# A change to a kernel

A Trainium2 kernel in Tile for eight cores. Each change is traced through the code before it is run; then its result is given, and at the end why.

## The inputs

From the reference program:

~~~python
kernel_name = 'mk_xattn_ffn_d1_seqx_r4_1e1269'
~~~

The reference program's inputs, by name, type and shape, before any split over the cores:

~~~text
x: bfloat16 [4, 512, 512]
ctx_512: bfloat16 [4, 512, 128]
L0_xattn_W0: bfloat16 [8, 128, 64]
L0_xattn_a_self0: bfloat16 [8, 64]
L0_xattn_a_neigh0: bfloat16 [8, 64]
L0_xattn_b0: bfloat16 [8, 64]
L0_xattn_W1: bfloat16 [8, 512, 64]
L0_xattn_a_self1: bfloat16 [8, 64]
L0_xattn_a_neigh1: bfloat16 [8, 64]
L0_xattn_b1: bfloat16 [8, 64]
L0_ffn_gate_up_proj: bfloat16 [4, 512, 1024]
L0_ffn_down_proj: bfloat16 [4, 512, 512]
~~~

## The kernel

This version passes the check below.

~~~python
from concourse import bass, mybir
from concourse.libnrt import (
    TRN2_NUM_CORES_PER_NODE,
    PhysicalAddress,
    get_dma_mask_from_physical,
    logical_to_physical_core_id,
)
from concourse.masks import make_identity
BF = mybir.dt.bfloat16
F32 = mybir.dt.float32
ALU = mybir.AluOpType
ACTF = mybir.ActivationFunctionType
ENG = mybir.EngineType
H = 8
O = 64
MASKV = -10000000000.0
def input_shard_spec():
    pair = ("core_a", "core_b")
    return {"x": (pair, "hbm", None), "ctx_512": (pair, None, None)}
def _route(arm, dst_rank):
    logical = arm.logical
    target = logical - logical % 8 + dst_rank
    phys = logical_to_physical_core_id(target, arm.node_id_4, trn_type="TRN2")
    mask = get_dma_mask_from_physical(arm.pa.phys, phys)
    return PhysicalAddress.from_phys(phys), mask
def kernel(tc, ins, outs):
    nc = tc.nc
    PE, ACT, DVE, POOL, SP = nc.tensor, nc.scalar, nc.vector, nc.gpsimd, nc.sync
    ins = {k: v[tuple(slice(None) for _ in v.shape)] for k, v in ins.items()}
    x, ctx, out = ins["x"], ins["ctx_512"], outs[0]
    out = out[tuple(slice(None) for _ in out.shape)]
    with (
        tc.sbuf_pool(name="const", bufs=1) as cp,
        tc.sbuf_pool(name="work", bufs=2) as wp,
        tc.psum_pool(name="big", bufs=4) as pb,
        tc.psum_pool(name="tp", bufs=2) as pt,
        tc.psum_pool(name="acc", bufs=2) as pa,
    ):
        hT = cp.tile([128, 2, 4, 128], BF, name="hT")
        hTm = cp.tile([128, 2, 4, 128], BF, name="hTm")
        gath = cp.tile([128, 8, 2, 512], BF, name="gath")
        with tc.collective(
            replica_groups=[list(range(8))], shared_outs=[hTm[:], gath[:]], sems=5
        ) as cc, tc.manual_schedule(
            engines={ENG.PE, ENG.Activation, ENG.DVE, ENG.Pool}
        ):
            ident = cp.tile([128, 128], BF, name="ident")
            make_identity(nc, ident[:])
            W0 = cp.tile([128, H, O], BF, name="W0")
            ACT.dma_start(W0[:], ins["L0_xattn_W0"].rearrange("h f o -> f h o"))
            hf = SP.snap(SP.partition_id() % 2)
            own, oth = hf * 256, 256 - hf * 256
            ctx_sb = cp.tile([128, 4, 128], BF, name="ctx_sb")
            for k, off in ((0, own), (1, oth)):
                SP.dma_start(
                    ctx_sb[64 * k : 64 * k + 64, :, :],
                    ctx[0, bass.ds(off, 256), :].rearrange("(g q) f -> g q f", q=4),
                )
            a_nat = [cp.tile([16, 2, O], BF, name="a_nat%d" % l) for l in range(2)]
            def load_a(l):
                for k, nm in enumerate(("a_self", "a_neigh")):
                    POOL.dma_start(a_nat[l][8 * k : 8 * k + 8, 0, :], ins["L0_xattn_%s%d" % (nm, l)])
            load_a(0)
            xm = cp.tile([128, 2, 2, 256], BF, name="xm")
            x_nat = cp.tile([128, 2, 512], BF, name="x_nat")
            xv = x[0].rearrange("(g b e) c -> e g b c", b=2, e=2)
            for k, off in ((0, own), (1, oth)):
                SP.dma_start(xm[:, :, k, :], xv[:, :, :, bass.ds(off, 256)])
            warm = cp.tile([128, 1], F32, name="warm")
            ACT.activation(warm[:], nc.const_aps.tensor(0.0, [128, 1], F32), ACTF.Exp)
            brow = cp.tile([128, 2, 512], BF, name="brow")
            DVE.memset(brow[:], 0.0)
            for l in range(2):
                SP.dma_start(
                    brow[0:1, l, :], ins["L0_xattn_b%d" % l].rearrange("h o -> (h o)").unsqueeze(0)
                )
            W1 = cp.tile([128, 4, H, O], BF, name="W1")
            for kc in range(4):
                SP.dma_start(
                    W1[:, kc],
                    ins["L0_xattn_W1"][:, 128 * kc : 128 * kc + 128, :].rearrange("h f o -> f h o"),
                )
            for e2 in range(2):
                SP.dma_start(x_nat[64 * e2 : 64 * e2 + 64, :, :], xv[e2])
            Wgu = cp.tile([128, 4, 4, 1024], BF, name="Wgu")
            Wd = cp.tile([128, 4, 4, 512], BF, name="Wd")
            for e in range(4):
                SP.dma_start(
                    Wgu[:, e], ins["L0_ffn_gate_up_proj"][e].rearrange("(k p) d -> p k d", p=128)
                )
                SP.dma_start(
                    Wd[:, e], ins["L0_ffn_down_proj"][e].rearrange("(k p) d -> p k d", p=128)
                )
            wa0 = cp.tile([128, 128], BF, name="wa0")
            POOL.memset(wa0[:], 0.0)
            pm = cp.tile([128, 4], F32, name="pm")
            POOL.memset(pm[:], 0.0)
            for lo, c, val in ((32, 0, 0.2), (0, 1, 1.0), (0, 2, 0.2), (32, 3, 1.0)):
                POOL.memset(pm[lo : lo + 8, c : c + 1], val)
            amask = cp.tile([128, 4, 2, 8], BF, name="amask")
            POOL.memset(amask[:], 0.0)
            for h2 in range(2):
                for c in range(4):
                    POOL.memset(amask[64 * h2 : 64 * h2 + 64, c, :, 2 * c + h2], 1.0)
            mhalf = cp.tile([128, 2], F32, name="mhalf")
            POOL.memset(mhalf[:], -0.5)
            feat = [cp.tile([128, 4, H, O + 1], BF, name="feat%d" % l) for l in range(2)]
            POOL.memset(feat[0][:, :, :, O : O + 1], 1.0)
            load_a(1)
            wa1 = cp.tile([128, 4, 128], BF, name="wa1")
            POOL.memset(wa1[:], 0.0)
            POOL.memset(feat[1][:, :, :, O : O + 1], 1.0)
            dmask = cp.tile([128, 8], BF, name="dmask")
            DVE.tensor_tensor(dmask[:], ident[:, 0:8], ident[:, 32:40], op=ALU.add)
            first = ident[:, 0:1].to_broadcast([128, 128])
            def wt(W, evac):
                WT_ps = pt.tile([128, 4, 128], BF, name="WT_ps", tag="tp")
                for c in range(4):
                    PE.transpose(
                        WT_ps[:, c, :], W[:, 2 * c : 2 * c + 2, :].rearrange("p h o -> p (h o)"), ident[:]
                    )
                WT = wp.tile([128, 4, 128], BF, name="WT")
                evac(WT[:], WT_ps[:])
                return WT
            def times_a(WT, l, wa, evac):
                wa_ps = pt.tile([128, 16], F32, name="wa_ps", tag="tp")
                for c in range(4):
                    PE.matmul(wa_ps[:], WT[:, c, :], A[l][:, c, :], start=c == 0, stop=c == 3)
                evac(
                    wa[:, 0:64].rearrange("p (s k) -> p s k", s=2)[:, :, 0:8],
                    wa_ps[:].rearrange("p (s k) -> p s k", s=2),
                )
            def rstd_of(mv, name):
                rstd = cp.tile([128, 1], F32, name=name + "_rstd")
                ve = cp.tile([128, 1], F32, name=name + "_ve")
                DVE.tensor_scalar(ve[:], mv[:, 1:2], 1e-5, None, op0=ALU.add)
                POOL.tensor_tensor(rstd[:], ve[:], mhalf[:, 0:1], op=ALU.pow)
                return rstd
            M = cp.tile([128, 2, 512], F32, name="M")
            def mask_stats(b):
                st = wp.tile([128, 6], F32, name="ln1_st")
                mv = wp.tile([128, 2], F32, name="ln1_mv")
                DVE.bn_stats(st[:], xm[:, b].rearrange("p k c -> p (k c)"))
                DVE.bn_aggr(mv[:], st[:])
                return mv, rstd_of(mv, "ln1_%d" % b)
            def mask(b, mv, rstd, eng):
                ma = wp.tile([128, 1], F32, name="ma")
                mb = wp.tile([128, 1], F32, name="mb")
                DVE.tensor_scalar(ma[:], rstd[:], -MASKV, None, op0=ALU.mult)
                DVE.scalar_tensor_tensor(mb[:], mv[:, 0:1], -1.0, ma[:], op0=ALU.mult, op1=ALU.mult)
                DVE.tensor_scalar(mb[:], mb[:], MASKV, None, op0=ALU.add)
                for k in range(2):
                    eng.tensor_scalar(
                        M[:, b, 256 * k : 256 * k + 256].rearrange("p (q g) -> p g q", q=4),
                        xm[:, b, k, :].rearrange("p (g q) -> p g q", q=4),
                        ma[:], mb[:], op0=ALU.mult, op1=ALU.add,
                    )
            def project(l, jc, pieces, pool=pt, tag="tp"):
                f_ps = pool.tile([128, 512], F32, name="f_ps", tag=tag)
                for k, (wgt, mv) in enumerate(pieces):
                    PE.matmul(f_ps[:], wgt, mv, start=k == 0, stop=False)
                PE.matmul(f_ps[:], first, brow[:, l, :], start=False, stop=True)
                ACT.copy(feat[l][:, jc, :, 0:O], f_ps[:].rearrange("p (h o) -> p h o", h=H))
            rhs = [cp.tile([128, 512], BF, name="rhs%d" % l) for l in range(2)]
            lhs = [cp.tile([128, 2, H, 128], BF, name="lhs%d" % l) for l in range(2)]
            sb = [cp.tile([128, 2, 128], BF, name="sb%d" % l) for l in range(2)]
            def make_rhs(l, c0, r_ps, eng=DVE):
                n = r_ps.shape[-1]
                dst = rhs[l][:, c0 : c0 + n]
                if eng is ACT:
                    ACT.activation(dst, r_ps, ACTF.Identity, bias=pm[:, 1:2], scale=pm[:, 0:1])
                else:
                    DVE.tensor_scalar(dst, r_ps, pm[:, 0:1], pm[:, 1:2], op0=ALU.mult, op1=ALU.add)
            def make_sb(l, b, r_ps, eng=DVE):
                if eng is ACT:
                    ACT.activation(
                        sb[l][:, b, :], r_ps, ACTF.Identity, bias=pm[:, 3:4], scale=pm[:, 2:3]
                    )
                else:
                    DVE.tensor_scalar(
                        sb[l][:, b, :], r_ps, pm[:, 2:3], pm[:, 3:4], op0=ALU.mult, op1=ALU.add
                    )
            def make_lhs(l, b, h0, h1, eng):
                eng.tensor_tensor(
                    lhs[l][:, b, h0:h1, :],
                    sb[l][:, b, :].unsqueeze(1).to_broadcast([128, h1 - h0, 128]),
                    dmask[:, h0:h1].unsqueeze(2).to_broadcast([128, h1 - h0, 128]),
                    op=ALU.mult,
                )
            class Attention:
                def __init__(self, l, out):
                    self.l, self.out = l, out
                    self.zt, self.Rt, self.pt_, self.ot = {}, {}, {}, {}
                    self.pTs, self.pTp, self.vx = {}, {}, {}
                def z(self, i, k):
                    b, hp = divmod(i, 4)
                    z_ps = self.zt[i, k] = pb.tile([128, 512], F32, name="z_ps", tag="big")
                    PE.matmul(
                        z_ps[:], lhs[self.l][:, b, 2 * hp + k, :], rhs[self.l][:], start=True, stop=True
                    )
                def relu(self, i, k):
                    R = self.Rt[i, k] = wp.tile([128, 512], BF, name="R", bufs=4)
                    ACT.activation(R[:], self.zt[i, k][:], ACTF.Relu, scale=4.0)
                def add(self, i, k):
                    PE.matmul(
                        self.zt[i, k][:], ident[:], self.Rt[i, k][:],
                        start=False, stop=True, skip_group_check=True,
                    )
                def soft(self, i, k):
                    ne = wp.tile([128, 512], F32, name="ne", bufs=4)
                    nm = wp.tile([128, 1], F32, name="nm", bufs=6)
                    DVE.tensor_tensor_reduce(
                        ne[:], self.zt[i, k][:], M[:, i // 4, :], scale=-1.0, scalar=3.0e38,
                        op0=ALU.add, op1=ALU.min, accum_out=nm[:],
                    )
                    p = self.pt_[i, k] = wp.tile([128, 512], BF, name="p", bufs=4)
                    ACT.activation(p[:], ne[:], ACTF.Exp, bias=nm[:], scale=-1.0)
                def trans(self, i, k):
                    if k == 0:
                        self.pTp[i] = pt.tile([128, 2, 4, 128], BF, name="pT_ps", tag="tp")
                        self.pTs[i] = wp.tile([128, 2, 4, 128], BF, name="pT", bufs=2)
                    for jc in range(4):
                        PE.transpose(
                            self.pTp[i][:, k, jc, :], self.pt_[i, k][:, 128 * jc : 128 * jc + 128], ident[:]
                        )
                def evac(self, i, ks=slice(0, 2)):
                    DVE.tensor_copy(self.pTs[i][:, ks], self.pTp[i][:, ks])
                def mul(self, i, k):
                    if k == 0 and (i >= 6 or i % 2 == 0):
                        o_ps = pa.tile([128, 4, O + 1], F32, name="o_ps", tag="acc")
                        self.ot[i] = o_ps[:, 0:2]
                        if i < 6:
                            self.ot[i, "pair"] = o_ps
                            self.ot[i + 1] = o_ps[:, 2:4]
                    pT = self.pTs[i, k] if i == 7 else self.pTs[i][:, k]
                    for jc in range(4):
                        PE.matmul(
                            self.ot[i][:, k, :], pT[:, jc, :],
                            feat[self.l][:, jc, 2 * (i % 4) + k, :], start=jc == 0, stop=jc == 3,
                        )
                def norm(self, i, n):
                    o = self.ot[i, "pair"] if n == 2 else self.ot[i]
                    rinv = wp.tile([128, 4], F32, name="rinv")[:, 0 : 2 * n]
                    v = wp.tile([128, 4, O], F32, name="v")[:, 0 : 2 * n]
                    ex = wp.tile([128, 4, O], F32, name="ex")[:, 0 : 2 * n]
                    DVE.reciprocal(rinv, o[:, :, O])
                    DVE.tensor_tensor(
                        v, o[:, :, 0:O], rinv.unsqueeze(2).to_broadcast([128, 2 * n, O]), op=ALU.mult
                    )
                    self.vx[i] = (v, ex)
                def expo(self, i):
                    v, ex = self.vx[i]
                    ACT.activation(ex, v, ACTF.Exp)
                def elu(self, i, n):
                    v, ex = self.vx[i]
                    self.out(i // 4, slice(2 * (i % 4), 2 * (i % 4) + 2 * n), v, ex)
                def start(self):
                    for k in range(2):
                        self.z(0, k)
                        self.relu(0, k)
                    for k in range(2):
                        self.z(1, k)
                    for k in range(2):
                        self.add(0, k)
                def step(self, i, fill=lambda where: None):
                    ahead = i + 1 < 8
                    if ahead and i > 0:
                        self.relu(i + 1, 0)
                    self.soft(i, 0)
                    fill("a")
                    if ahead:
                        if i == 0:
                            self.relu(i + 1, 0)
                        self.relu(i + 1, 1)
                    self.soft(i, 1)
                    if i >= 1:
                        self.trans(i - 1, 1)
                    if i >= 2:
                        self.mul(i - 2, 0)
                        self.mul(i - 2, 1)
                    if i + 2 < 8:
                        self.z(i + 2, 0)
                    if ahead:
                        self.add(i + 1, 0)
                    if i >= 1:
                        self.evac(i - 1)
                    if i >= 3 and i % 2 == 1:
                        self.norm(i - 3, 2)
                        self.expo(i - 3)
                    if i >= 4 and i % 2 == 0:
                        self.elu(i - 4, 2)
                    fill("b")
                    if i < 7:
                        self.trans(i, 0)
                    if i + 2 < 8:
                        self.z(i + 2, 1)
                    if ahead:
                        self.add(i + 1, 1)
                    fill("c")
                def last(self, fill=lambda: None):
                    self.soft(7, 0)
                    self.soft(7, 1)
                    self.trans(6, 1)
                    self.mul(5, 0)
                    self.mul(5, 1)
                    self.evac(6)
                    fill()
                    for k in range(2):
                        t7 = pt.tile([128, 4, 128], BF, name="pT_ps7", tag="tp")
                        s7 = self.pTs[7, k] = wp.tile([128, 4, 128], BF, name="pT7")
                        for jc in range(4):
                            PE.transpose(
                                t7[:, jc, :], self.pt_[7, k][:, 128 * jc : 128 * jc + 128], ident[:]
                            )
                        if k == 0:
                            DVE.tensor_copy(s7[:], t7[:])
                            self.norm(4, 2)
                            self.mul(6, 0)
                            self.mul(6, 1)
                        else:
                            ACT.copy(s7[:], t7[:])
                    self.mul(7, 0)
                    self.mul(7, 1)
                    self.expo(4)
                def rest(self, fill=lambda: None):
                    self.norm(6, 1)
                    self.expo(6)
                    self.elu(4, 2)
                    self.norm(7, 1)
                    self.expo(7)
                    self.elu(6, 1)
                    fill()
                    self.elu(7, 1)
            zero = cp.tile([128, 512], BF, name="zero")
            DVE.memset(zero[:], 0.0)
            def heat(n, pool=pb, tag="big"):
                h_ps = pool.tile([128, 512], F32, name="h_ps", tag=tag)
                for _ in range(n):
                    PE.matmul(h_ps[:], zero[:, 0:128], zero[:], start=True, stop=True)
            heat(7)
            cT_ps = pt.tile([128, 4, 128], BF, name="cT_ps", tag="tp")
            for q in range(4):
                PE.transpose(cT_ps[:, q, :], ctx_sb[:, q, :], ident[:])
            ctxT = cp.tile([128, 2, 4, 64], BF, name="ctxT")
            DVE.tensor_copy(
                ctxT[:].rearrange("p t q g -> p q t g"),
                cT_ps[:].rearrange("p q (t g) -> p q t g", t=2),
            )
            WT0 = wt(W0, ACT.copy)
            A = [cp.tile([128, 4, 16], BF, name="A%d" % l) for l in range(2)]
            def make_A(l):
                DVE.tensor_copy(a_nat[l][:, 1, :], a_nat[l][:, 0, :])
                aT_ps = pt.tile([128, 16], BF, name="aT_ps", tag="tp")
                PE.transpose(aT_ps[:], a_nat[l][:].rearrange("p d o -> p (d o)"), ident[0:16, 0:16])
                aT = wp.tile([128, 16], BF, name="aT")
                DVE.tensor_copy(aT[:], aT_ps[:])
                DVE.tensor_tensor(
                    A[l][:],
                    amask[:].rearrange("p c s h -> p c (s h)"),
                    aT[:].unsqueeze(1).to_broadcast([128, 4, 16]),
                    op=ALU.mult,
                )
            heat(1)
            make_A(0)
            heat(1)
            cflat = ctxT[:].rearrange("p t q g -> p (t q g)")
            W0f = W0[:].rearrange("p h o -> p (h o)")
            def feat0(jc):
                project(0, jc, [(cflat[:, 128 * jc : 128 * jc + 128], W0f)])
            times_a(WT0, 0, wa0[:], DVE.tensor_copy)
            heat(1)
            rs_ps = pt.tile([128, 256], F32, name="rs_ps", tag="tp")
            PE.matmul(rs_ps[:], wa0[:], cflat[:, 0:256], start=True, stop=True)
            rn_ps = pa.tile([128, 512], F32, name="rn_ps", tag="acc")
            PE.matmul(rn_ps[:], wa0[:], cflat, start=True, stop=True)
            make_sb(0, 0, rs_ps[:, 0:128])
            make_rhs(0, 0, rn_ps[:], ACT)
            make_lhs(0, 0, 0, 2, DVE)
            feat0(0)
            feat0(1)
            mv_0, rstd_0 = mask_stats(0)
            make_lhs(0, 0, 2, 4, DVE)
            make_sb(0, 1, rs_ps[:, 128:256])
            mask(0, mv_0, rstd_0, DVE)
            make_lhs(0, 0, 4, 8, POOL)
            hb = [cp.tile([128, H, O], BF, name="hb%d" % b) for b in range(2)]
            def out0(b, hs, v, ex):
                DVE.tensor_scalar(ex, ex, 1.0, -1.0, op0=ALU.min, op1=ALU.add)
                DVE.tensor_tensor(hb[b][:, hs, :], v, ex, op=ALU.max)
            at0 = Attention(0, out0)
            at0.start()
            hh = (hT, hTm)
            W1f = [W1[:, kc].rearrange("p h o -> p (h o)") for kc in range(4)]
            hTp = {}
            def h_trans(b, kcs):
                if b not in hTp:
                    hTp[b] = pt.tile([128, 4, 128], BF, name="hT_ps", tag="tp")
                hflat = hb[b][:].rearrange("p h o -> p (h o)")
                for kc in kcs:
                    PE.transpose(hTp[b][:, kc, :], hflat[:, 128 * kc : 128 * kc + 128], ident[:])
                if kcs[-1] == 3:
                    DVE.tensor_copy(hT[:, b], hTp[b][:])
            def send_h(b):
                for arm in tc.SwitchCoreId([ENG.Pool], n=4 * TRN2_NUM_CORES_PER_NODE):
                    r = arm.logical % 8
                    to, mask = _route(arm, r ^ 1)
                    cc.remote_dma(
                        hTm[:, b], hT[:, b], remote_sem=cc.sems[b],
                        pid=to.pnc, routing_id=to.rid, dma_engine_mask=mask,
                    )
                cc.wait_inc(cc.sems[b], 16, acquire=[hTm[:, b]])
            def rows1(t, b, eng=DVE):
                r_ps = pb.tile([128, 128], F32, name="r_ps1", tag="big")
                for kc in range(4):
                    PE.matmul(
                        r_ps[:], wa1[:, kc, :], hh[t][:, b, kc, :], start=kc == 0, stop=kc == 3
                    )
                if t == 0:
                    make_sb(1, b, r_ps[:], eng)
                make_rhs(1, 256 * t + 128 * b, r_ps[:], eng)
            def feat1(t, b, **kw):
                project(1, 2 * t + b, [(hh[t][:, b, kc, :], W1f[kc]) for kc in range(4)], **kw)
            WT1 = {}
            def fill0(i):
                def fill(where):
                    if where == "a" and i == 0:
                        feat0(2)
                    if where == "b" and i == 0:
                        feat0(3)
                        mv_1, rstd_1 = mask_stats(1)
                        mask(1, mv_1, rstd_1, POOL)
                        make_lhs(0, 1, 0, 4, POOL)
                        make_lhs(0, 1, 4, 8, POOL)
                    if where == "b" and i == 1:
                        make_A(1)
                    if where == "b" and 3 <= i < 7:
                        times_a(WT1[i - 3], 1, wa1[:, i - 3, :], DVE.tensor_copy)
                    if where == "c" and 2 <= i < 6:
                        WT1[i - 2] = wt(W1[:, i - 2], ACT.copy if i % 2 else DVE.tensor_copy)
                    if where == "c" and i == 6:
                        h_trans(0, (0, 1, 2, 3))
                        send_h(0)
                return fill
            for i in range(7):
                at0.step(i, fill0(i))
            at0.last(lambda: rows1(0, 0, ACT))
            make_lhs(1, 0, 0, 4, POOL)
            make_lhs(1, 0, 4, 8, POOL)
            on_big = dict(pool=pb, tag="big")
            feat1(0, 0, **on_big)
            at0.rest(lambda: h_trans(1, (0, 1, 2)))
            h_trans(1, (3,))
            send_h(1)
            rows1(1, 0, ACT)
            feat1(1, 0, **on_big)
            rows1(0, 1)
            make_lhs(1, 1, 0, 4, POOL)
            make_lhs(1, 1, 4, 8, POOL)
            heat(3)
            rows1(1, 1)
            x2 = cp.tile([128, 2, 512], F32, name="x2")
            xm1 = cp.tile([128, 2, 512], F32, name="xm1")
            obuf = cp.tile([128, 2, 512], BF, name="obuf")
            st2 = [cp.tile([128, n, 6], F32, name="st2_%d" % n) for n in (2, 4)]
            ov = out.rearrange("b (hf g bl e) c -> e bl g (b hf) c", hf=2, bl=2, e=2)
            def out1(b, hs, v, ex):
                cols = slice(64 * hs.start, 64 * hs.stop)
                vf = v.rearrange("p h o -> p (h o)")
                ef = ex.rearrange("p h o -> p (h o)")
                POOL.tensor_tensor(vf, vf, x_nat[:, b, cols], op=ALU.add)
                DVE.scalar_tensor_tensor(ef, ef, 1.0, xm1[:, b, cols], op0=ALU.min, op1=ALU.add)
                DVE.tensor_tensor(x2[:, b, cols], vf, ef, op=ALU.max)
                w = (256, 128)[b]
                for c in range(cols.start, cols.stop, w):
                    DVE.bn_stats(st2[b][:, c // w, :], x2[:, b, c : c + w])
            xT, yp, gu, th, it, mvr = {}, {}, {}, {}, {}, {}
            def ffn_stats(b):
                mv2 = wp.tile([128, 2], F32, name="mv2")
                DVE.bn_aggr(mv2[:], st2[b][:].rearrange("p a s -> p (a s)"))
                mvr[b] = (mv2, rstd_of(mv2, "ln2_%d" % b))
            def ffn_norm(b):
                mv2, rstd2 = mvr[b]
                xn = wp.tile([128, 512], BF, name="xn")
                xT_ps = pt.tile([128, 4, 128], BF, name="xT_ps", tag="tp")
                for half in range(2):
                    cols = slice(256 * half, 256 * half + 256)
                    DVE.tensor_scalar(
                        xn[:, cols], x2[:, b, cols], mv2[:, 0:1], rstd2[:],
                        op0=ALU.subtract, op1=ALU.mult,
                    )
                    for kc in (2 * half, 2 * half + 1):
                        PE.transpose(xT_ps[:, kc, :], xn[:, 128 * kc : 128 * kc + 128], ident[:])
                xT[b] = wp.tile([128, 4, 128], BF, name="xT")
                DVE.tensor_copy(xT[b][:], xT_ps[:])
            def ffn_gu(b, e2, part):
                e = 2 * b + e2
                gu[b, e2, part] = pb.tile([128, 256], F32, name="gu_ps", tag="big")
                for d in range(4):
                    for kc in range(4):
                        PE.matmul(
                            gu[b, e2, part][:, 64 * d : 64 * d + 64],
                            Wgu[:, e, kc, 512 * part + 128 * d : 512 * part + 128 * d + 128],
                            xT[b][:, kc, 64 * e2 : 64 * e2 + 64],
                            start=kc == 0, stop=kc == 3,
                        )
                if part == 0:
                    th[b, e2] = wp.tile([128, 256], F32, name="th")
                    ACT.activation(th[b, e2][:], gu[b, e2, 0][:], ACTF.Tanh, scale=0.5)
            def ffn_act(b, e2, part):
                t, g = th[b, e2], gu[b, e2, part]
                if part == 0:
                    DVE.scalar_tensor_tensor(
                        t[:], t[:], 1.0, g[:], op0=ALU.add, op1=ALU.mult
                    )
                else:
                    it[b, e2] = wp.tile([128, 256], BF, name="it")
                    DVE.scalar_tensor_tensor(
                        it[b, e2][:], t[:], 0.5, g[:], op0=ALU.mult, op1=ALU.mult
                    )
            def ffn_down(b, e2):
                e = 2 * b + e2
                ps = slice(64 * e2, 64 * e2 + 64)
                yp[b, e2] = pa.tile([128, 512], F32, name="y_ps", tag="acc")
                for kc in range(4):
                    PE.matmul(
                        yp[b, e2][ps, :], it[b, e2][:, 64 * kc : 64 * kc + 64], Wd[:, e, kc, :],
                        start=kc == 0, stop=kc == 3,
                    )
            def ffn_out(b, e2):
                ps = slice(64 * e2, 64 * e2 + 64)
                DVE.tensor_tensor(obuf[ps, b, :], yp[b, e2][ps, :], x2[ps, b, :], op=ALU.add)
            def gather(piece, b, es):
                ps = slice(64 * es[0], 64 * es[-1] + 64)
                sem = cc.sems[2 + piece]
                for arm in tc.SwitchCoreId([ENG.Pool, ENG.SP], n=4 * TRN2_NUM_CORES_PER_NODE):
                    r = arm.logical % 8
                    if r == 0:
                        for e2 in es:
                            hs = slice(64 * e2, 64 * e2 + 64)
                            SP.dma_start(ov[e2, b][:, 0:1], obuf[hs, b : b + 1, :])
                        total = sum(bin(_route_mask(arm, s)).count("1") for s in range(1, 8))
                        cc.wait_inc(sem, total, acquire=[gath[ps, :, b, :]])
                        for e2 in es:
                            hs = slice(64 * e2, 64 * e2 + 64)
                            SP.dma_start(ov[e2, b][:, 1:8], gath[hs, 1:8, b, :])
                    else:
                        to, mask = _route(arm, 0)
                        cc.remote_dma(
                            gath[ps, r, b, :], obuf[ps, b, :], remote_sem=sem,
                            pid=to.pnc, routing_id=to.rid, dma_engine_mask=mask,
                        )
            at1 = Attention(1, out1)
            POOL.tensor_scalar(xm1[:], x_nat[:], 1.0, -1.0, op0=ALU.mult, op1=ALU.add)
            at1.start()
            def fill1(i):
                def fill(where):
                    if where == "a" and i == 0:
                        feat1(0, 1)
                    if where == "b" and i == 0:
                        feat1(1, 1)
                    if where == "c" and i == 6:
                        ffn_stats(0)
                return fill
            for i in range(7):
                at1.step(i, fill1(i))
            at1.last()
            ffn_norm(0)
            at1.rest()
            for e2 in range(2):
                ffn_gu(0, e2, 0)
                ffn_gu(0, e2, 1)
            ffn_stats(1)
            ffn_act(0, 0, 0)
            ffn_act(0, 0, 1)
            ffn_down(0, 0)
            ffn_norm(1)
            ffn_act(0, 1, 0)
            ffn_act(0, 1, 1)
            ffn_out(0, 0)
            ffn_gu(1, 0, 0)
            ffn_gu(1, 0, 1)
            ffn_down(0, 1)
            ffn_act(1, 0, 0)
            ffn_act(1, 0, 1)
            ffn_gu(1, 1, 0)
            ffn_gu(1, 1, 1)
            ffn_out(0, 1)
            gather(0, 0, (0, 1))
            ffn_down(1, 0)
            ffn_act(1, 1, 0)
            ffn_act(1, 1, 1)
            ffn_out(1, 0)
            gather(1, 1, (0,))
            ffn_down(1, 1)
            ffn_out(1, 1)
            gather(2, 1, (1,))
def _route_mask(arm, src_rank):
    base = arm.logical - arm.logical % 8
    src = logical_to_physical_core_id(base + src_rank, arm.node_id_4, trn_type="TRN2")
    return get_dma_mask_from_physical(src, arm.pa.phys)
~~~

## The check

Each version is built for the chip and then run in the instruction-level simulator with its race detector on. The run must end, and the outputs must be finite and agree with the reference within bounds. A version can fail by a data race, a semaphore race, a deadlock, NaN or inf, wrong values, a read of memory that it has not written, or a refusal by the build. The simulator fills memory that was never written with NaN and refuses most reads of bytes that still belong to an earlier tile. Tile gives a tile its slot at its first write; tiles of one tag take their slots in the order in which the code first writes them, while other ready work may be reordered; a deadlock over slots is found when the kernel is built.

## Change 1, to the kernel above

~~~diff
--- before.py
+++ after.py
@@ -113,20 +113,24 @@
             dmask = cp.tile([128, 8], BF, name="dmask")
             DVE.tensor_tensor(dmask[:], ident[:, 0:8], ident[:, 32:40], op=ALU.add)
             first = ident[:, 0:1].to_broadcast([128, 128])
-            def wt(W, evac):
+            def wt(W):
                 WT_ps = pt.tile([128, 4, 128], BF, name="WT_ps", tag="tp")
                 for c in range(4):
                     PE.transpose(
                         WT_ps[:, c, :], W[:, 2 * c : 2 * c + 2, :].rearrange("p h o -> p (h o)"), ident[:]
                     )
+                return WT_ps
+            def wt_out(WT_ps, evac):
                 WT = wp.tile([128, 4, 128], BF, name="WT")
                 evac(WT[:], WT_ps[:])
                 return WT
-            def times_a(WT, l, wa, evac):
-                wa_ps = pt.tile([128, 16], F32, name="wa_ps", tag="tp")
+            def times_a(WT, l):
+                wa_ps = pa.tile([128, 16], F32, name="wa_ps", tag="acc")
                 for c in range(4):
                     PE.matmul(wa_ps[:], WT[:, c, :], A[l][:, c, :], start=c == 0, stop=c == 3)
-                evac(
+                return wa_ps
+            def wa_out(wa_ps, wa):
+                DVE.tensor_copy(
                     wa[:, 0:64].rearrange("p (s k) -> p s k", s=2)[:, :, 0:8],
                     wa_ps[:].rearrange("p (s k) -> p s k", s=2),
                 )
@@ -155,11 +159,13 @@
                         xm[:, b, k, :].rearrange("p (g q) -> p g q", q=4),
                         ma[:], mb[:], op0=ALU.mult, op1=ALU.add,
                     )
-            def project(l, jc, pieces, pool=pt, tag="tp"):
+            def project(l, pieces, pool=pt, tag="tp"):
                 f_ps = pool.tile([128, 512], F32, name="f_ps", tag=tag)
                 for k, (wgt, mv) in enumerate(pieces):
                     PE.matmul(f_ps[:], wgt, mv, start=k == 0, stop=False)
                 PE.matmul(f_ps[:], first, brow[:, l, :], start=False, stop=True)
+                return f_ps
+            def project_out(l, jc, f_ps):
                 ACT.copy(feat[l][:, jc, :, 0:O], f_ps[:].rearrange("p (h o) -> p h o", h=H))
             rhs = [cp.tile([128, 512], BF, name="rhs%d" % l) for l in range(2)]
             lhs = [cp.tile([128, 2, H, 128], BF, name="lhs%d" % l) for l in range(2)]
@@ -254,7 +260,7 @@
                 def elu(self, i, n):
                     v, ex = self.vx[i]
                     self.out(i // 4, slice(2 * (i % 4), 2 * (i % 4) + 2 * n), v, ex)
-                def start(self):
+                def start(self, fill):
                     for k in range(2):
                         self.z(0, k)
                         self.relu(0, k)
@@ -262,16 +268,14 @@
                         self.z(1, k)
                     for k in range(2):
                         self.add(0, k)
+                    fill()
                 def step(self, i, fill=lambda where: None):
-                    ahead = i + 1 < 8
-                    if ahead and i > 0:
-                        self.relu(i + 1, 0)
+                    self.relu(i + 1, 0)
                     self.soft(i, 0)
+                    if i >= 4 and i % 2 == 0:
+                        self.expo(i - 4)
                     fill("a")
-                    if ahead:
-                        if i == 0:
-                            self.relu(i + 1, 0)
-                        self.relu(i + 1, 1)
+                    self.relu(i + 1, 1)
                     self.soft(i, 1)
                     if i >= 1:
                         self.trans(i - 1, 1)
@@ -280,31 +284,27 @@
                         self.mul(i - 2, 1)
                     if i + 2 < 8:
                         self.z(i + 2, 0)
-                    if ahead:
-                        self.add(i + 1, 0)
+                    self.add(i + 1, 0)
                     if i >= 1:
                         self.evac(i - 1)
                     if i >= 3 and i % 2 == 1:
                         self.norm(i - 3, 2)
-                        self.expo(i - 3)
                     if i >= 4 and i % 2 == 0:
                         self.elu(i - 4, 2)
-                    fill("b")
-                    if i < 7:
-                        self.trans(i, 0)
+                    self.trans(i, 0)
                     if i + 2 < 8:
                         self.z(i + 2, 1)
-                    if ahead:
-                        self.add(i + 1, 1)
+                    self.add(i + 1, 1)
                     fill("c")
-                def last(self, fill=lambda: None):
+                def last(self, fill):
                     self.soft(7, 0)
+                    fill("a")
                     self.soft(7, 1)
                     self.trans(6, 1)
                     self.mul(5, 0)
                     self.mul(5, 1)
                     self.evac(6)
-                    fill()
+                    fill("b")
                     for k in range(2):
                         t7 = pt.tile([128, 4, 128], BF, name="pT_ps7", tag="tp")
                         s7 = self.pTs[7, k] = wp.tile([128, 4, 128], BF, name="pT7")
@@ -322,14 +322,14 @@
                     self.mul(7, 0)
                     self.mul(7, 1)
                     self.expo(4)
-                def rest(self, fill=lambda: None):
                     self.norm(6, 1)
                     self.expo(6)
-                    self.elu(4, 2)
+                    fill("c")
                     self.norm(7, 1)
                     self.expo(7)
+                    self.elu(4, 2)
                     self.elu(6, 1)
-                    fill()
+                    fill("d")
                     self.elu(7, 1)
             zero = cp.tile([128, 512], BF, name="zero")
             DVE.memset(zero[:], 0.0)
@@ -346,12 +346,14 @@
                 ctxT[:].rearrange("p t q g -> p q t g"),
                 cT_ps[:].rearrange("p q (t g) -> p q t g", t=2),
             )
-            WT0 = wt(W0, ACT.copy)
+            WT0 = wt_out(wt(W0), ACT.copy)
             A = [cp.tile([128, 4, 16], BF, name="A%d" % l) for l in range(2)]
-            def make_A(l):
+            def a_trans(l):
                 DVE.tensor_copy(a_nat[l][:, 1, :], a_nat[l][:, 0, :])
                 aT_ps = pt.tile([128, 16], BF, name="aT_ps", tag="tp")
                 PE.transpose(aT_ps[:], a_nat[l][:].rearrange("p d o -> p (d o)"), ident[0:16, 0:16])
+                return aT_ps
+            def make_A(l, aT_ps):
                 aT = wp.tile([128, 16], BF, name="aT")
                 DVE.tensor_copy(aT[:], aT_ps[:])
                 DVE.tensor_tensor(
@@ -361,13 +363,13 @@
                     op=ALU.mult,
                 )
             heat(1)
-            make_A(0)
+            make_A(0, a_trans(0))
             heat(1)
             cflat = ctxT[:].rearrange("p t q g -> p (t q g)")
             W0f = W0[:].rearrange("p h o -> p (h o)")
             def feat0(jc):
-                project(0, jc, [(cflat[:, 128 * jc : 128 * jc + 128], W0f)])
-            times_a(WT0, 0, wa0[:], DVE.tensor_copy)
+                return project(0, [(cflat[:, 128 * jc : 128 * jc + 128], W0f)])
+            wa_out(times_a(WT0, 0), wa0[:])
             heat(1)
             rs_ps = pt.tile([128, 256], F32, name="rs_ps", tag="tp")
             PE.matmul(rs_ps[:], wa0[:], cflat[:, 0:256], start=True, stop=True)
@@ -376,8 +378,7 @@
             make_sb(0, 0, rs_ps[:, 0:128])
             make_rhs(0, 0, rn_ps[:], ACT)
             make_lhs(0, 0, 0, 2, DVE)
-            feat0(0)
-            feat0(1)
+            project_out(0, 0, feat0(0))
             mv_0, rstd_0 = mask_stats(0)
             make_lhs(0, 0, 2, 4, DVE)
             make_sb(0, 1, rs_ps[:, 128:256])
@@ -388,7 +389,10 @@
                 DVE.tensor_scalar(ex, ex, 1.0, -1.0, op0=ALU.min, op1=ALU.add)
                 DVE.tensor_tensor(hb[b][:, hs, :], v, ex, op=ALU.max)
             at0 = Attention(0, out0)
-            at0.start()
+            fp0 = {}
+            def start0():
+                fp0[1] = feat0(1)
+            at0.start(start0)
             hh = (hT, hTm)
             W1f = [W1[:, kc].rearrange("p h o -> p (h o)") for kc in range(4)]
             hTp = {}
@@ -398,8 +402,8 @@
                 hflat = hb[b][:].rearrange("p h o -> p (h o)")
                 for kc in kcs:
                     PE.transpose(hTp[b][:, kc, :], hflat[:, 128 * kc : 128 * kc + 128], ident[:])
-                if kcs[-1] == 3:
-                    DVE.tensor_copy(hT[:, b], hTp[b][:])
+            def h_out(b):
+                DVE.tensor_copy(hT[:, b], hTp[b][:])
             def send_h(b):
                 for arm in tc.SwitchCoreId([ENG.Pool], n=4 * TRN2_NUM_CORES_PER_NODE):
                     r = arm.logical % 8
@@ -419,50 +423,72 @@
                     make_sb(1, b, r_ps[:], eng)
                 make_rhs(1, 256 * t + 128 * b, r_ps[:], eng)
             def feat1(t, b, **kw):
-                project(1, 2 * t + b, [(hh[t][:, b, kc, :], W1f[kc]) for kc in range(4)], **kw)
-            WT1 = {}
+                return project(1, [(hh[t][:, b, kc, :], W1f[kc]) for kc in range(4)], **kw)
+            def feat1_out(t, b, f_ps):
+                project_out(1, 2 * t + b, f_ps)
+            WTp, WT1, wap, keep = {}, {}, {}, {}
             def fill0(i):
                 def fill(where):
-                    if where == "a" and i == 0:
-                        feat0(2)
-                    if where == "b" and i == 0:
-                        feat0(3)
-                        mv_1, rstd_1 = mask_stats(1)
-                        mask(1, mv_1, rstd_1, POOL)
-                        make_lhs(0, 1, 0, 4, POOL)
-                        make_lhs(0, 1, 4, 8, POOL)
-                    if where == "b" and i == 1:
-                        make_A(1)
-                    if where == "b" and 3 <= i < 7:
-                        times_a(WT1[i - 3], 1, wa1[:, i - 3, :], DVE.tensor_copy)
-                    if where == "c" and 2 <= i < 6:
-                        WT1[i - 2] = wt(W1[:, i - 2], ACT.copy if i % 2 else DVE.tensor_copy)
-                    if where == "c" and i == 6:
-                        h_trans(0, (0, 1, 2, 3))
-                        send_h(0)
+                    if where == "a":
+                        if i == 0:
+                            project_out(0, 1, fp0[1])
+                            fp0[2] = feat0(2)
+                            keep["aT"] = a_trans(1)
+                        if i == 1:
+                            project_out(0, 2, fp0[2])
+                            make_A(1, keep["aT"])
+                            keep["mv"] = mask_stats(1)
+                            fp0[3] = feat0(3)
+                        if i == 2:
+                            project_out(0, 3, fp0[3])
+                            make_lhs(0, 1, 0, 4, POOL)
+                            mask(1, *keep["mv"], POOL)
+                            make_lhs(0, 1, 4, 8, POOL)
+                        if 2 <= i < 6:
+                            kc = i - 2
+                            WT1[kc] = wt_out(WTp[kc], ACT.copy if kc % 2 else DVE.tensor_copy)
+                        if 3 <= i < 7:
+                            wa_out(wap[i - 3], wa1[:, i - 3, :])
+                    if where == "c":
+                        if 2 <= i < 6:
+                            wap[i - 2] = times_a(WT1[i - 2], 1)
+                        if 1 <= i < 5:
+                            WTp[i - 1] = wt(W1[:, i - 1])
+                        if i == 6:
+                            h_trans(0, (0, 1, 2, 3))
                 return fill
             for i in range(7):
                 at0.step(i, fill0(i))
-            at0.last(lambda: rows1(0, 0, ACT))
-            make_lhs(1, 0, 0, 4, POOL)
-            make_lhs(1, 0, 4, 8, POOL)
             on_big = dict(pool=pb, tag="big")
-            feat1(0, 0, **on_big)
-            at0.rest(lambda: h_trans(1, (0, 1, 2)))
+            def last0(where):
+                if where == "a":
+                    h_out(0)
+                    send_h(0)
+                if where == "b":
+                    rows1(0, 0, ACT)
+                    make_lhs(1, 0, 0, 4, POOL)
+                    make_lhs(1, 0, 4, 8, POOL)
+                if where == "c":
+                    keep["f00"] = feat1(0, 0, **on_big)
+                if where == "d":
+                    feat1_out(0, 0, keep["f00"])
+                    h_trans(1, (0, 1, 2))
+            at0.last(last0)
             h_trans(1, (3,))
+            h_out(1)
             send_h(1)
             rows1(1, 0, ACT)
-            feat1(1, 0, **on_big)
+            f10 = feat1(1, 0, **on_big)
             rows1(0, 1)
+            feat1_out(1, 0, f10)
             make_lhs(1, 1, 0, 4, POOL)
             make_lhs(1, 1, 4, 8, POOL)
-            heat(3)
+            feat1_out(0, 1, feat1(0, 1, **on_big))
             rows1(1, 1)
             x2 = cp.tile([128, 2, 512], F32, name="x2")
             xm1 = cp.tile([128, 2, 512], F32, name="xm1")
             obuf = cp.tile([128, 2, 512], BF, name="obuf")
             st2 = [cp.tile([128, n, 6], F32, name="st2_%d" % n) for n in (2, 4)]
-            ov = out.rearrange("b (hf g bl e) c -> e bl g (b hf) c", hf=2, bl=2, e=2)
             def out1(b, hs, v, ex):
                 cols = slice(64 * hs.start, 64 * hs.stop)
                 vf = v.rearrange("p h o -> p (h o)")
@@ -482,16 +508,24 @@
                 mv2, rstd2 = mvr[b]
                 xn = wp.tile([128, 512], BF, name="xn")
                 xT_ps = pt.tile([128, 4, 128], BF, name="xT_ps", tag="tp")
+                if b == 0:
+                    sh = wp.tile([128, 1], F32, name="sh")
+                    POOL.tensor_tensor(sh[:], mv2[:, 0:1], rstd2[:], op=ALU.mult)
+                    POOL.tensor_scalar(sh[:], sh[:], -1.0, 0.0, op0=ALU.mult, op1=ALU.add)
+                    POOL.tensor_scalar(
+                        xn[:], x2[:, b, :], rstd2[:], sh[:], op0=ALU.mult, op1=ALU.add
+                    )
                 for half in range(2):
                     cols = slice(256 * half, 256 * half + 256)
-                    DVE.tensor_scalar(
-                        xn[:, cols], x2[:, b, cols], mv2[:, 0:1], rstd2[:],
-                        op0=ALU.subtract, op1=ALU.mult,
-                    )
+                    if b == 1:
+                        DVE.tensor_scalar(
+                            xn[:, cols], x2[:, b, cols], mv2[:, 0:1], rstd2[:],
+                            op0=ALU.subtract, op1=ALU.mult,
+                        )
                     for kc in (2 * half, 2 * half + 1):
                         PE.transpose(xT_ps[:, kc, :], xn[:, 128 * kc : 128 * kc + 128], ident[:])
                 xT[b] = wp.tile([128, 4, 128], BF, name="xT")
-                DVE.tensor_copy(xT[b][:], xT_ps[:])
+                ACT.copy(xT[b][:], xT_ps[:])
             def ffn_gu(b, e2, part):
                 e = 2 * b + e2
                 gu[b, e2, part] = pb.tile([128, 256], F32, name="gu_ps", tag="big")
@@ -529,20 +563,18 @@
             def ffn_out(b, e2):
                 ps = slice(64 * e2, 64 * e2 + 64)
                 DVE.tensor_tensor(obuf[ps, b, :], yp[b, e2][ps, :], x2[ps, b, :], op=ALU.add)
+            ov2 = out.rearrange("b (hf g bl e) c -> bl e g (b hf) c", hf=2, bl=2, e=2)
             def gather(piece, b, es):
                 ps = slice(64 * es[0], 64 * es[-1] + 64)
                 sem = cc.sems[2 + piece]
+                dst = ov2[b] if len(es) == 2 else ov2[b][es[0]]
                 for arm in tc.SwitchCoreId([ENG.Pool, ENG.SP], n=4 * TRN2_NUM_CORES_PER_NODE):
                     r = arm.logical % 8
                     if r == 0:
-                        for e2 in es:
-                            hs = slice(64 * e2, 64 * e2 + 64)
-                            SP.dma_start(ov[e2, b][:, 0:1], obuf[hs, b : b + 1, :])
+                        SP.dma_start(dst[..., 0:1, :], obuf[ps, b : b + 1, :])
                         total = sum(bin(_route_mask(arm, s)).count("1") for s in range(1, 8))
                         cc.wait_inc(sem, total, acquire=[gath[ps, :, b, :]])
-                        for e2 in es:
-                            hs = slice(64 * e2, 64 * e2 + 64)
-                            SP.dma_start(ov[e2, b][:, 1:8], gath[hs, 1:8, b, :])
+                        SP.dma_start(dst[..., 1:8, :], gath[ps, 1:8, b, :])
                     else:
                         to, mask = _route(arm, 0)
                         cc.remote_dma(
@@ -551,41 +583,44 @@
                         )
             at1 = Attention(1, out1)
             POOL.tensor_scalar(xm1[:], x_nat[:], 1.0, -1.0, op0=ALU.mult, op1=ALU.add)
-            at1.start()
+            at1.start(lambda: None)
             def fill1(i):
                 def fill(where):
                     if where == "a" and i == 0:
-                        feat1(0, 1)
-                    if where == "b" and i == 0:
-                        feat1(1, 1)
+                        keep["f11"] = feat1(1, 1)
+                    if where == "a" and i == 1:
+                        feat1_out(1, 1, keep["f11"])
                     if where == "c" and i == 6:
                         ffn_stats(0)
                 return fill
             for i in range(7):
                 at1.step(i, fill1(i))
-            at1.last()
-            ffn_norm(0)
-            at1.rest()
-            for e2 in range(2):
-                ffn_gu(0, e2, 0)
-                ffn_gu(0, e2, 1)
+            def last1(where):
+                if where == "c":
+                    ffn_norm(0)
+                    ffn_gu(0, 0, 0)
+                    ffn_gu(0, 0, 1)
+                if where == "d":
+                    ffn_act(0, 0, 0)
+                    ffn_gu(0, 1, 0)
+                    ffn_gu(0, 1, 1)
+            at1.last(last1)
             ffn_stats(1)
-            ffn_act(0, 0, 0)
             ffn_act(0, 0, 1)
             ffn_down(0, 0)
+            ffn_act(0, 1, 0)
             ffn_norm(1)
-            ffn_act(0, 1, 0)
             ffn_act(0, 1, 1)
             ffn_out(0, 0)
             ffn_gu(1, 0, 0)
+            ffn_down(0, 1)
             ffn_gu(1, 0, 1)
-            ffn_down(0, 1)
+            ffn_out(0, 1)
+            gather(0, 0, (0, 1))
             ffn_act(1, 0, 0)
             ffn_act(1, 0, 1)
             ffn_gu(1, 1, 0)
             ffn_gu(1, 1, 1)
-            ffn_out(0, 1)
-            gather(0, 0, (0, 1))
             ffn_down(1, 0)
             ffn_act(1, 1, 0)
             ffn_act(1, 1, 1)
~~~

### Trace

1. Hunks in order.
   - `wt`, `times_a`, `project` are split into a PE half and an evacuation half. `wa_ps` moves from tag `tp` to `acc`.
   - `start` takes a fill. `step` moves `relu`, moves `expo` one step later, and drops fill "b".
   - `last` takes fills "a" to "d" and absorbs `rest`; `elu(4, 2)` now follows `norm(7, 1)`.
   - `make_A`, `feat0`, `h_trans` and `feat1` are split, and the fills are rewritten (tags `tp`, `acc`, `big`).
   - `heat(3)` goes. `feat1(0, 1)` moves ahead of `at1`.
   - `ffn_norm(0)` normalises on POOL with a new tile `sh`; `xT` is copied by ACT.
   - `gather` uses `ov2` with merged DMAs. The tail is reordered.

2. Tag `tp`, 2 slots, prologue to step 1. `rs_ps` and f0 are held, and `feat0(1)` in `start0` needs one of them. `make_sb(0, 1, ...)` on DVE and `project_out(0, 0, ...)` on ACT precede it in the text and need no later PE work. In step 0, f2 and `aT_ps` take the slots after f0 and f1 are read. `trans(0, 0)` then writes pT0 while f2 and `aT_ps` are both live. Can ACT reach `project_out(0, 2, fp0[2])` in step 1 without it? ACT first needs `relu(1,1)`, the exps of `soft(0,1)` and `soft(1,0)`, and `relu(2,0)`. Their PE sources are z(1,1), add(0,1), add(1,0) and z(2,0), all written before `self.trans(i, 0)`. No cycle.

3. Tag `tp`, step 1 onward. f3 takes the slot left by f2 or `aT_ps`; both readers come earlier. pT1 takes pT0's slot after `evac(0)`, which is written before `self.trans(i, 0)`. `WTp[0]` needs f3 released by `project_out(0, 3, ...)` in step 2 on ACT. Before that, ACT needs relu(3,0) and exp(2,0), hence z(3,0) and add(2,0), both ahead of `wt` on PE. In a middle trip, i=3, pT3 and `WTp[2]` follow `evac(2)` and the wt_out of `WTp[1]`. In step 6, pT6 and `hT_ps` are held. `h_out(0)` and `evac(6)` free them before the `pT_ps7` tiles.

4. Tag `acc`, 2 slots. o0 is written in step 2 and `wap[0]` at its end. In step 3 `wa_out(wap[0])` and `norm(0, 2)` both precede `wap[1]`. Step 4 runs wa_out(wap1), o2, wap2; step 5 runs wa_out(wap2), norm(2,2), wap3; step 6 runs wa_out(wap3), o4. In `last`, o6 takes the free slot and o7 takes o4's, after `self.norm(4, 2)`. Closed.

5. Data for the moved reads. `expo(0)` is in step 4 and `norm(0,2)` in step 3; `elu(0,2)` follows expo in step 4. `mul(0, 0)` in step 2 reads feat[0] after all four `project_out` calls. `z(4,0)` in step 2 reads lhs made by `make_lhs(0, 1, 0, 4, POOL)` in the same step's fill "a". `make_A(1)` in step 1 precedes `times_a(WT1[0], 1)` in step 2. `wa1[:, 3]` is written in step 6, before `rows1(0, 0, ACT)` in fill "b". Each name has a prior writer.

6. Work-pool slots in `last`. The pool is `tc.sbuf_pool(name="work", bufs=2)`, and `norm` allocates `v = wp.tile([128, 4, O], F32, name="v")` and `ex` with no `bufs` of their own, so each has 2 slots. First writes of `v`, by DVE in `norm`:
   - v0 in step 3, slot 0; last read by `elu(0,2)` in step 4.
   - v2 in step 5, slot 1; last read by `elu(2,2)` in step 6.
   - v4 in `last` at k == 0, slot 0.
   - v6 at `self.norm(6, 1)`, slot 1.
   - v7 at `self.norm(7, 1)`, which needs slot 0 or slot 1.

7. Question: is v4 or v6 released before v7's first write? The new lines read `self.norm(6, 1)`, `self.expo(6)`, `fill("c")`, `self.norm(7, 1)`, `self.expo(7)`, `self.elu(4, 2)`, `self.elu(6, 1)`. v4 is last read by `elu(4, 2)`, through `DVE.tensor_tensor(hb[b][:, hs, :], v, ex, op=ALU.max)`. v6 is last read by `elu(6, 1)`. Both stand after `norm(7, 1)`. Before the change `elu(4, 2)` stood ahead of `norm(7, 1)`, so slot 0 was free.

8. Could DVE run `elu(4, 2)` first? The block is under `tc.manual_schedule(engines={ENG.PE, ENG.Activation, ENG.DVE, ENG.Pool})`, so DVE's stream is taken in written order, and the Trainium skill states that VectorE's queue is strict FIFO. The multiply writing v7 waits for a slot that only a later DVE instruction frees. Only a builder that still hoists ready DVE work past the blocked multiply would escape. Apart from that, the wait is circular: v7 needs elu(4,2), and elu(4,2) sits behind v7 on one engine. `fill("c")` holds only `feat1(0, 0)` in at0, so nothing there releases v.

9. Second layer. In `at1`, `out1` reads `v` on POOL and then on DVE, still inside `elu(4, 2)` after `norm(7, 1)`. The DVE reads hold v4, so the same cycle recurs. `ex` has the same count: ex7 is first written by `expo(7)` on ACT and needs ex4, which `elu(4, 2)` on DVE frees. That alone could resolve, since ACT can wait while DVE goes on; the DVE write of v7 cannot.

10. Remaining places.
   - `sh` and the POOL normalisation use SBUF operands only, with x·rstd − mean·rstd as the value, matching the old formula.
   - `ACT.copy(xT[b][:], xT_ps[:])` reads PSUM, which ScalarE may do.
   - `dst[..., 1:8, :]` for a two-half piece is [2, 64, 7, 512] against [128, 7, 512]. The passing load `xm[:, :, k, :]` from `xv[...]` already pairs [2, 64, 2, 256] with [128, 2, 256]. Order e, then g, matches partition 64·e2 + g.
   - Semaphore totals in `gather` and `send_h` are unchanged.
   - `feat1(0, 1)` reads hT[:, 1] after `h_out(1)`.
   - `h_trans(1, (0, 1, 2))` reads heads 0 to 5 after elu(4,2) and elu(6,1).

11. Weighing. The PSUM reorderings in steps 2 to 4 close. The one fault is the two-slot tag `v` in `last`: three live tiles v4, v6, v7 on an engine in written order. It arises in layer 0, on every core, and does not depend on timing. The forecast is a slot deadlock found at the build.

Verdict before the run: it deadlocks (chance of passing: 7 in 100).

### Result

The version deadlocked.

~~~text
concourse.bass_interp.DeadlockException: Deadlock detected!
Tile v_1243 (needed by I-1246, InstTensorTensor from kernel.py::253) is waiting for a slot of tag 'v' (without tag= or offset=, a tile's tag is its name) of pool 'work' (bufs=2); all of that tag's slots are held by v_1200, v_1231.
If the tiles on a line above must be live at the same time, raise bufs= for their tag or give some of them another tag.
Core 0, ins I-1247, InstActivation from kernel.py::259 deadlocked waiting for instruction I-1246, InstTensorTensor from kernel.py::253 to complete in instruction I-1247
Core 0, ins I-1248, InstTensorScalarPtr from kernel.py::389 deadlocked waiting for instruction I-1246, InstTensorTensor from kernel.py::253 to start in instruction I-1248
Core 0, ins I-1249, InstTensorTensor from kernel.py::390 deadlocked waiting for instruction I-1248, InstTensorScalarPtr from kernel.py::389 to complete in instruction I-1249
Core 0, ins I-1250, InstTensorScalarPtr from kernel.py::389 deadlocked waiting for instruction I-1249, InstTensorTensor from kernel.py::390 to start in instruction I-1250
Core 0, ins I-1251, InstTensorTensor from kernel.py::390 deadlocked waiting for instruction I-1250, InstTensorScalarPtr from kernel.py::389 to complete in instruction I-1251
Core 0, ins I-1252, InstTensorCopy from kernel.py::169 deadlocked waiting for instruction I-1247, InstActivation from kernel.py::259 to start in instruction I-1252
Core 0, ins I-1254, InstMatmult from kernel.py::404 deadlocked waiting for instruction I-1249, InstTensorTensor from kernel.py::390 to complete in instruction I-1254
Core 0, ins I-1255, InstMatmult from kernel.py::404 deadlocked waiting for instruction I-1249, InstTensorTensor from kernel.py::390 to complete in instruction I-1255
Core 0, ins I-1255, InstMatmult from kernel.py::404 deadlocked waiting for instruction I-1254, InstMatmult from kernel.py::404 to start in instruction I-1255
Core 0, ins I-1256, InstMatmult from kernels/tile_own_dd95fc
~~~

## Trying a fix

Steps 7 and 8 found it: v_1243 is v7, the write I-1246 is the multiply in `norm(7, 1)`, v_1200 and v_1231 are v4 and v6, and I-1248 starts `elu(4, 2)`. Three `v` and three `ex` slots supply the overlap and keep the new order.

~~~diff
--- before.py
+++ after.py
@@ -248,6 +248,6 @@
                     o = self.ot[i, "pair"] if n == 2 else self.ot[i]
                     rinv = wp.tile([128, 4], F32, name="rinv")[:, 0 : 2 * n]
-                    v = wp.tile([128, 4, O], F32, name="v")[:, 0 : 2 * n]
-                    ex = wp.tile([128, 4, O], F32, name="ex")[:, 0 : 2 * n]
+                    v = wp.tile([128, 4, O], F32, name="v", bufs=3)[:, 0 : 2 * n]
+                    ex = wp.tile([128, 4, O], F32, name="ex", bufs=3)[:, 0 : 2 * n]
                     DVE.reciprocal(rinv, o[:, :, O])
                     DVE.tensor_tensor(
~~~

With three slots, v4, v6 and v7 coexist, and `norm(7, 1)` takes the slot that v2 left in step 6; the second layer repeats this. The cost is 2 KiB per partition, against tiles that total roughly 160 KiB of about 208 KiB. The first deadlock may have hidden another in the second layer's tail or a shape refusal in `gather`. Recounting tags `tp`, `acc`, `big`, `th` and `it` there shows no cycle, so a pass is likely. Chance of passing: 87 in 100.

The patched version was refused by the build.

~~~text
ValueError: Unable to balance aps with more than 3 dims for APs out and gath_111 with shapes [2, 64, 7, 512] and [128, 7, 1, 512]; aps [[512, 2], [2048, 64], [131072, 7], [1, 512]] and [[8192, 128], [1024, 7], [1, 1], [1, 512]]
Generated at kernel.py:577
ant_traceback:   File "test.py", line 546, in test_kernel
_ret = kernel(tc, ins, outs)
File "kernel.py", line 619, in kernel
gather(0, 0, (0, 1))
File "kernel.py", line 577, in gather
SP.dma_start(dst[..., 1:8, :], gath[ps, 1:8, b, :])
I-2361:  SP DMACopy wait:S[DMAHW6_88]>=32 wait:S[DMAHOSTGEN0_88]>=16 wait:S[collective_2_88]>=80 out=[sym_ap(out)] in=[sym_ap(gath_111)] queue=qSPDynamicHW mode=Copy oob_is_err=True cce_op=AluOpType.bypass single_packet=False ant_dge_precooked=False  update:S[DMAHW6_88]+=16 layer=timed_kernel
~~~

### A second try, on top of the first

The first fault is gone: the message names a refused copy and no slot, a second fault that it hid. In `gather(0, 0, (0, 1))`, `SP.dma_start(dst[..., 1:8, :], gath[ps, 1:8, b, :])` pairs [2, 64, 7, 512] with [128, 7, 1, 512]. The output steps 512, 2048, 131072 and 1 cannot fold: 64 · 2048 is 131072, but 7 ranks lie inside the 64 rows, and e steps 512. Four dims remain, and the balancer takes three. Step 10 compared shapes with the `xm` load, whose DRAM g and b steps, 2048 and 1024, do fold. The change's merge of the two halves set it off. A repair can issue one copy per half, [64, 7, 512] each. The local copy has one rank, hence three dims, and stays merged; pieces 1 and 2 already carry one half.

~~~diff
--- before.py
+++ after.py
@@ -575,5 +575,7 @@
                         total = sum(bin(_route_mask(arm, s)).count("1") for s in range(1, 8))
                         cc.wait_inc(sem, total, acquire=[gath[ps, :, b, :]])
-                        SP.dma_start(dst[..., 1:8, :], gath[ps, 1:8, b, :])
+                        for e2 in es:
+                            hs = slice(64 * e2, 64 * e2 + 64)
+                            SP.dma_start(ov2[b][e2][:, 1:8], gath[hs, 1:8, b, :])
                     else:
                         to, mask = _route(arm, 0)
~~~

Each half now gives [64, 7, 512] on both sides, three real dims, the form the passing kernel used with `ov[e2, b]`. Rows, ranks and the acquired part of `gath` are unchanged, so the wait for the remote counts still covers both copies. The refused instruction already carried semaphore waits, so scheduling likely closed. What remains is risk from the simulator run: a race or wrong values in the reordered layers, which the recount does not suggest. Chance of passing: 90 in 100.

The patched version passed the check.

The run confirms that three `v` slots and one copy per half let the build finish and the simulated outputs pass; the patched version was not run on a chip. Both patches cure their faults. The second gives up one part of the change: rank 0's merged copy of seven ranks in piece 0 becomes two, while the local copy stays merged. The third `ex` slot was not tested alone, so its need is not proven.

## Why change 1 failed

A tile's first write waits for a free slot of its tag. On a manually ordered engine, a release written behind that write cannot come first. The rule comes from the message and the code order. In the passing kernel `self.elu(4, 2)` stood before `self.norm(7, 1)`, so one of the two `v` slots was already released. The wider `ex` is not needed for this cycle (not run): at two slots it would stall only ACT while DVE went on.

The second fault has its own rule, from the build's message: when the two sides of a DMA have to be balanced, neither may keep more than three dims after folding. Dims of size above 1 fold only where the outer step equals the inner step times its count. The passing kernel copied `ov[e2, b][:, 1:8]` half by half, which leaves rows, ranks and columns: three dims. A merge over `e2` adds a fourth dim unless one of the others has size 1, as in the local copy of one rank.

On a chip. The build stops while the instructions are being ordered, so no program exists and nothing reaches a chip.

The trace in hindsight. The forecast was right. Steps 6 to 8 decided it: v4, v6 and v7 on two slots, with both releases written after `norm(7, 1)` on DVE. Step 8 left open "Only a builder that still hoists ready DVE work"; the message settles that, since I-1248 waits for I-1246 "to start". Step 9's second case, the same order in `at1`, was not reached in the first run; the patched version keeps that order and passes with three `v` slots. Its remark on `ex` is neither confirmed nor refuted by the message, which names only a slot of `v`: I-1247 reads what I-1246 writes and waits for it in any case.

Step 10 accepted the merged copy in `gather` by its shape and its partition order. The comparison with the `xm` load did not carry over, because the steps of that load fold to three dims and those of the seven-rank copy do not. The first deadlock hid this until the first try. Step 11 was therefore wrong to call the `v` slots the one fault: the change held two. The tail's `big` slots were not traced in steps 2 to 4; the patched version keeps that order.

To carry over. When a change moves the last reader of a rotating tile past a later allocation of the same tag on a manually ordered engine, count the live tiles at that first write against `bufs`, and check that the release does not stand behind it on that engine. When it merges DMAs, compare steps as well as shapes: count the dims that remain after folding.
